# A change to a kernel

A Trainium2 kernel in raw Bass for eight cores. Each change is traced through the code before it is run; then its result is given, and at the end why.

## The inputs

From the reference program:

~~~python
kernel_name = 'mk_seq_preln_d1_jaxref_r8_b2f98b'
_drawn_inputs = setup_inputs
def setup_inputs(seed: int=0):
    np.random.seed(seed)
    _w = jnp.asarray
    def _L0_attn_setup():
        import jax, jax.numpy as jnp
        import numpy as np
        N_HEADS = 32
        ROPE_THETA = 10000.0
        def _rope_cos_sin(sl, head_dim, dtype):
            inv_freq = 1.0 / ROPE_THETA ** (jnp.arange(0, head_dim, 2, dtype=jnp.float32) / head_dim)
            pos = jnp.arange(sl, dtype=jnp.float32)
            freqs = pos[:, None] * inv_freq[None, :]
            emb = jnp.concatenate([freqs, freqs], axis=-1)
            return (jnp.cos(emb).astype(dtype), jnp.sin(emb).astype(dtype))
        def _rotate_half(x):
            h = x.shape[-1] // 2
            return jnp.concatenate([-x[..., h:], x[..., :h]], axis=-1)
        key = jax.random.key(seed)
        ks = jax.random.split(key, 5)
        bs, sl, hs = (2, 256, 512)
        scale = hs ** (-0.5)
        return {'hidden_states': jax.random.normal(ks[0], (bs, sl, hs), jnp.float32), 'wq': jax.random.normal(ks[1], (hs, hs), jnp.float32) * scale, 'wk': jax.random.normal(ks[2], (hs, hs), jnp.float32) * scale, 'wv': jax.random.normal(ks[3], (hs, hs), jnp.float32) * scale, 'wo': jax.random.normal(ks[4], (hs, hs), jnp.float32) * scale}
    _L0_attn_in = _L0_attn_setup()
    def _L0_ffn_setup():
        import jax, jax.numpy as jnp
        import numpy as np
        import math
        B, S, IN, OUT = (4, 256, 512, 512)
        E, R, K = (8, 64, 128)
        SCALE = 64.0 / 64.0
        MULTIPLIER = 1.0
        key = jax.random.key(seed)
        ks = jax.random.split(key, 6)
        return {'x': jax.random.normal(ks[0], (B, S, IN), jnp.float32), 'W_org': jax.random.normal(ks[1], (OUT, IN), jnp.float32) * 0.02, 'lora_down': jax.random.normal(ks[2], (E, IN, R), jnp.float32) * 0.02, 'lora_up': jax.random.normal(ks[3], (E, R, OUT), jnp.float32) * 0.02, 'lora_keys': jax.random.normal(ks[4], (E, K), jnp.float32), 'Wq': jax.random.normal(ks[5], (K, IN), jnp.float32) * 0.02}
    _L0_ffn_in = _L0_ffn_setup()
    _d = {'L0_attn_hidden_states': _L0_attn_in['hidden_states'], 'L0_attn_wq': _L0_attn_in['wq'], 'L0_attn_wk': _L0_attn_in['wk'], 'L0_attn_wv': _L0_attn_in['wv'], 'L0_attn_wo': _L0_attn_in['wo'], 'L0_ffn_W_org': _L0_ffn_in['W_org'], 'L0_ffn_lora_down': _L0_ffn_in['lora_down'], 'L0_ffn_lora_up': _L0_ffn_in['lora_up'], 'L0_ffn_lora_keys': _L0_ffn_in['lora_keys'], 'L0_ffn_Wq': _L0_ffn_in['Wq']}
    _x0 = _d['L0_attn_hidden_states']
    _d['L0_attn_hidden_states'] = jax.random.normal(jax.random.fold_in(jax.random.key(seed), 1), (2, 1024, 512), dtype=_x0.dtype)
    del _x0
    return _d
def setup_inputs(seed=0):
    import zlib
    import numpy as np
    out = dict(_drawn_inputs(seed))
    spreads = {}
    factors = {'L0_ffn_lora_keys': 23.6, 'L0_ffn_Wq': 27.221}
    for name, (base, spread) in spreads.items():
        noise = np.random.default_rng([zlib.crc32(name.encode()), seed]).standard_normal(out[name].shape)
        drawn = base * np.exp(spread * noise) if base else spread * noise
        out[name] = jnp.asarray(drawn.astype(out[name].dtype))
    for name, factor in factors.items():
        out[name] = (out[name] * factor).astype(out[name].dtype)
    return out
~~~

## The kernel

This version passes the check below. Parts that the changes do not touch are left out, as marked.

~~~python
from contextlib import ExitStack
import concourse.bass as bass
from concourse import mybir
ALU = mybir.AluOpType
ACT = mybir.ActivationFunctionType
AX = mybir.AxisListType
F32 = mybir.dt.float32
F32R = mybir.dt.float32r
BF16 = mybir.dt.bfloat16
P = 128
CORES = 8
HEADS = 32
THETA = 10000.0
EPS = 1e-5
EXPERTS, RANK, KEY = 8, 64, 128
EARLY_BLOCKS = {1: [(0, 0)], 2: [(0, 1)], 3: [(1, 0)], 4: [(1, 1)], 9: [(0, 2)], 10: [(1, 2)], 11: [(2, 0), (2, 1)]}
DMA = 16
def wait(eng, sem, value):
    if value > 0:
        eng.wait_ge(sem, value)
class Sizes:
    def __init__(s, seq, dim):
        s.S, s.D = seq, dim
        s.HD = dim // HEADS
        s.HALF = s.HD // 2
        s.DC = dim // P
        s.CT = 512
        s.NC = seq // s.CT
        s.TT = s.CT // P
        s.KT = seq // P
        s.SG = HEADS // 16
        s.NU = 2 * s.SG
        s.GH = 4
        s.G = HEADS // s.GH
        s.ROWS = 6 * s.HD
        s.ER = EXPERTS * RANK // P
Q_RUNS = [(0, 3), (0, 2), (0, 1)]
K_PARTS = [(0, 3), (1, 2), (2, 1)]
# ... lines 39 to 44 stand in the diff
    return pe.matmul(out, a_lo, b_hi, start=False, stop=last, **how)
NEWTON_STEPS = 4
def rsqrt_newton(dve, small, s_step, base, s_sqrt, roots):
    v, h, t, r = small
    dve.wait_ge(s_sqrt, roots)
# ... lines 50 to 57 left out
class Stacks:
    def __init__(s, nc, z, sb, sem):
        s.z = z
        s.q = [sb(f"q_stack{n}", [P, z.NC, z.GH, z.CT], BF16) for n in range(2)]
        s.k = [sb(f"k_stack{n}", [P, z.NC, z.GH, z.CT], BF16) for n in range(2)]
        s.s_loaded = [[sem(f"stack_loaded{n}_{qc}") for qc in range(z.NC)] for n in range(RING)]
        s.s_qk = sem("scores_ready")
        s.s_ones = sem("k_stack_ones_ready")
        s.s_put = [sem(f"parts_stored{n}") for n in range(5)]
        s.parts = {n: nc.dram_tensor(f"{n}_parts", [z.NC * z.G, 3, 2, z.HALF, z.GH, z.CT], BF16,
                                     kind="Internal").ap() for n in "qk"}
    def third(s, sb):
        z = s.z
        s.q.append(sb("q_stack2", [P, z.NC, z.GH, z.CT], BF16))
        s.k.append(sb("k_stack2", [P, z.NC, z.GH, z.CT], BF16))
    def load(s, sp, g, tc):
        z, par = s.z, g % RING
        own_q, own_k = (s.parts[n][g + tc * z.G].rearrange("s f e h t -> (s f e) (h t)") for n in "qk")
        row = 0
        for part, n in Q_RUNS:
            sp.dma_start(s.q[par][row:row + z.HD * n, tc].rearrange("p h t -> p (h t)"),
                         own_q[z.HD * part:z.HD * (part + n)]).then_inc(s.s_loaded[par][tc], DMA)
            row += z.HD * n
        row = 0
        for part, times in K_PARTS:
            src = own_k[z.HD * part:z.HD * (part + 1)].rearrange("(a p) t -> a p t", a=1)
# ... lines 84 to 91 stand in the diff
    def __init__(s, nc, z, c, stacks, sb, sem):
        s.z, s.c, s.stacks = z, c, stacks
        s.ROWS = MP * z.GH * z.TT
        s.top = sb("row_max", [P, 2, z.NC, z.GH, z.TT], F32)
        s.top2 = sb("row_max_early_keys", [P, 2, z.GH, z.TT], F32)
        s.neg = sb("neg_parts", [P, z.NC, MP, z.GH, z.TT], BF16)
        s.rows = [sb(f"neg_rows{n}", [s.ROWS, P], BF16) for n in range(z.NC)]
# ... lines 99 to 103 left out
        def tiles(qc):
            for qt in range(z.TT):
                for kc in range(qc + 1):
                    width = z.CT if kc < qc else (qt + 1) * P
                    n = z.CT // width
                    for h in range(0, z.GH, n):
                        yield qc, qt, kc, width, h, min(n, z.GH - h)
        whole = [("tile", g, t) for g in range(z.G) for qc in range(z.NC) for t in tiles(qc)]
        last = {(g, t[0]): k for k, (kind, g, t) in enumerate(whole)}
        s.items, s.turn_at = [], {}
        for k, item in enumerate(whole):
            s.items.append(item)
            s.items += [("turn",) + key for key, at in last.items()
                        if k == min(at + (2 if key == (0, z.NC - 1) else 5), len(whole) - 1)]
        for k, (kind, g, what) in enumerate(s.items):
            if kind == "turn":
                s.turn_at[g, what] = k
# ... lines 121 to 123 left out
        s.before = s.turn_at[0, z.NC - 1] + 1
        s.until = [s.last_tile[min(g + 2, z.G - 1), 0 if g + 2 < z.G else z.NC - 1] + 1 for g in range(z.G)]
        for g in range(3):
            s.until[g] = s.before + (s.until[2] - s.before) * (g + 1) // 3
        s.until[z.G - 2:] = [len(s.items)] * 2
    def slot(s, g, step):
        lo, hi = s.until[g - 1] if g else s.before, s.until[g]
# ... lines 131 to 133 left out
    def fill(s, pe, banks, lo, hi):
        z = s.z
        for k in range(lo, hi):
            kind, g, what = s.items[k]
            par, bank = g % RING, banks[k % 3]
            wait(pe, s.s_taken, k - 2)
            if kind == "turn":
                pe.wait_ge(s.s_neg, MP * (z.NC * g + what + 1))
                pe.transpose(bank[0:s.ROWS, 0:P // 2].bitcast(BF16), s.neg[:, what].rearrange("p s h t -> p (s h t)"),
# ... lines 143 to 145 left out
            if k in s.first_tiles:
                s.stacks.loaded(pe, g, qc)
            for j in range(heads):
                mm = pe.matmul(bank[:, j * width:(j + 1) * width], s.stacks.q[par][0:z.ROWS, qc, h0 + j, qt * P:(qt + 1) * P],
                               s.stacks.k[par][0:z.ROWS, kc, h0 + j, 0:width],
# ... lines 151 to 156 left out
    def negate(s, dve, g, qc):
        base = MP * (s.z.NC * g + qc)
        m = s.top[:, g % 2, qc].rearrange("p h t -> p (h t)")
        part = [s.neg[:, qc, n].rearrange("p h t -> p (h t)") for n in range(MP)]
        dve.tensor_scalar(part[0], m, -1.0, None, ALU.mult).then_inc(s.s_neg, 1)
        dve.wait_ge(s.s_neg, base + 1)
        dve.scalar_tensor_tensor(out=part[1], in0=m, scalar=-1.0, in1=part[0],
                                 op0=ALU.mult, op1=ALU.subtract).then_inc(s.s_neg, 1)
    def take(s, dve, banks, lo, hi):
        z = s.z
        for k in range(lo, hi):
# ... lines 168 to 170 left out
            if kind == "turn":
                wait(dve, s.s_rows[what], DMA * g)
                dve.tensor_copy(s.rows[what][:, :], bank[0:s.ROWS, 0:P // 2].bitcast(BF16)).then_inc(s.s_taken, 1)
                continue
            qc, qt, kc, width, h, heads = what
            to = (s.top2[:, par] if kc < qc else s.top[:, par, qc])[:, h:h + heads, qt]
# ... lines 177 to 185 left out
    def turns_before(s, g, step, steps, lag=2):
        at = g * steps + step - lag
# ... lines 188 to 190 left out
    def load_rows(s, act, g, qc):
        act.wait_ge(s.s_taken, s.turn_at[g, qc] + 1)
        act.dma_start(s.stacks.q[g % RING][s.z.ROWS:s.z.ROWS + MP, qc], s.rows[qc][:, :]).then_inc(s.s_rows[qc], DMA)
class Values:
    def __init__(s, z, sb, sem):
        s.z = z
        s.all = sb("values", [P, z.NC, z.G, z.TT, z.GH * z.HD], F32)
        s.group = [sb(f"v_group{n}", [P, z.KT, z.GH, 2 * z.HD], F32) for n in range(2)]
        s.s_ones = sem("v_ones_ready")
        s.s_projected = sem("v_projected")
        s.s_stored = sem("v_stored")
        s.s_group = sem("v_group_chunk_ready")
    def copy(s, pool, g, chunk):
        z = s.z
        to = s.group[g % 2][:, chunk * z.TT:(chunk + 1) * z.TT, :, 0:z.HD]
        pool.tensor_copy(to.rearrange("p t h f -> p (t h) f"),
                         s.all[:, chunk, g].rearrange("p t (h f) -> p (t h) f", f=z.HD)).then_inc(s.s_group, 1)
    def residual(s):
        return s.all[:, :, :, :, :].rearrange("p c g t f -> p (c g t f)").rearrange("p (n d) -> p n d", n=s.z.KT)
class Finish:
    def __init__(s, nc, z, c, sb, sem):
        s.z, s.c = z, c
        s.LAST = z.G // 2 - 1
# ... lines 214 to 238 left out
    def rows_out(s, sp, g):
        sp.wait_ge(s.s_raw, s.z.NC * (g + 1))
        sp.dma_start(s.bounce[g].rearrange("h r t -> (h r) t"),
                     s.raw[:, :, :].rearrange("p c t -> p (c t)")).then_inc(s.s_bounce, DMA)
    def sums_in(s, sp, g):
        z = s.z
        sp.wait_ge(s.s_bounce, DMA * (g + 1))
        wait(sp, s.s_back, DMA * g)
        sp.dma_start(s.sums[:, :], s.bounce[g][:, z.HD].rearrange("h (x y) -> h x y", x=P // z.GH)).then_inc(s.s_sums, DMA)
    def rows_in(s, sp, g):
        z, half = s.z, 64 * (g % 2)
        sp.wait_ge(s.s_bounce, DMA * (g + 1))
        wait(sp, s.s_div, g // 2)
        sp.dma_start(s.num[half:half + 64, :], s.bounce[g][:, 0:z.HD]).then_inc(s.s_num, DMA)
    def invert(s, dve, g):
        dve.wait_ge(s.s_sums, DMA * (g + 1))
        dve.reciprocal(s.sums[:, :], s.sums[:, :]).then_inc(s.s_inv, 1)
    def inverse_out(s, sp, g):
        sp.wait_ge(s.s_inv, g + 1)
        sp.dma_start(s.inverse[g].rearrange("h (x y) -> h x y", x=P // s.z.GH), s.sums[:, :]).then_inc(s.s_back, DMA)
    def inverse_in(s, sp, g):
        z, half = s.z, 64 * (g % 2)
        sp.wait_ge(s.s_back, DMA * (g + 1))
        one = s.inverse[g:g + 1].rearrange("a h t -> h a t").broadcast_to([z.GH, z.HD, z.S])
        sp.dma_start(s.inv[half:half + 64, :], one).then_inc(s.s_spread, DMA)
    def divide(s, eng, pair):
        eng.wait_ge(s.s_num, DMA * (2 * pair + 2))
        eng.wait_ge(s.s_spread, DMA * (2 * pair + 2))
        wait(eng, s.s_lo, pair)
        eng.tensor_tensor(s.attn[:, :], s.num[:, :], s.inv[:, :], ALU.mult).then_inc(s.s_div, 1)
    def upper(s, eng, copy, pair):
        eng.wait_ge(s.s_div, pair + 1)
        copy(s.hi[:, pair, :], s.attn[:, :]).then_inc(s.s_hi, 1)
    def lower(s, eng, pair):
        eng.wait_ge(s.s_hi, pair + 1)
        eng.tensor_tensor(s.lo[:, pair, :], s.attn[:, :], s.hi[:, pair, :].bitcast(F32), ALU.subtract).then_inc(s.s_lo, 1)
    def divide_first(s, dve):
        dve.wait_ge(s.s_num, DMA * (s.z.G - 1))
        dve.wait_ge(s.s_spread, DMA * (s.z.G - 1))
        dve.wait_ge(s.s_lo, s.LAST)
        dve.tensor_tensor(s.attn[0:64, :], s.num[0:64, :], s.inv[0:64, :], ALU.mult).then_inc(s.s_div, 1)
    def upper_first(s, dve):
        dve.wait_ge(s.s_div, s.LAST + 1)
        dve.tensor_copy(s.hi[0:64, s.LAST, :], s.attn[0:64, :]).then_inc(s.s_hi, 1)
    def lower_first(s, dve):
        dve.wait_ge(s.s_hi, s.LAST + 1)
        dve.tensor_tensor(s.lo[0:64, s.LAST, :], s.attn[0:64, :], s.hi[0:64, s.LAST, :].bitcast(F32),
                          ALU.subtract).then_inc(s.s_lo, 1)
# ... lines 287 to 292 left out
    def divide_last(s, dve, chunk, bank):
        z = s.z
        rows = bank[:, :].rearrange("p (t h r) -> p t h r", t=z.TT, h=z.GH)
        dve.wait_ge(s.s_turned, chunk + 1)
        dve.reciprocal(s.inv_last[:, :, :], rows[:, :, :, z.HD]).then_inc(s.s_inv_last, 1)
        dve.wait_ge(s.s_inv_last, chunk + 1)
        wait(dve, s.s_rows, chunk)
        each = s.inv_last[:, :, :].rearrange("p t (h a) -> p (t h) a", a=1).broadcast_to([P, z.TT * z.GH, z.HD])
        dve.tensor_tensor(s.attn_last[:, :, :, :].rearrange("p t h f -> p (t h) f"),
                          rows[:, :, :, 0:z.HD].rearrange("p t h f -> p (t h) f"), each, ALU.mult).then_inc(s.s_last, 1)
# ... lines 303 to 308 left out
    def cols(s, chunk):
        return slice(chunk * s.z.CT, (chunk + 1) * s.z.CT)
    def upper_last(s, eng, copy, chunk, bank):
        eng.wait_ge(s.s_rows, chunk + 1)
        copy(s.hi[64:, s.LAST, s.cols(chunk)], bank[64:, :]).then_inc(s.s_hi, 1)
    def lower_last(s, dve, chunk, bank):
        cols = s.cols(chunk)
        dve.wait_ge(s.s_hi, s.LAST + chunk + 2)
        dve.tensor_tensor(s.lo[64:, s.LAST, cols], bank[64:, :], s.hi[64:, s.LAST, cols].bitcast(F32),
                          ALU.subtract).then_inc(s.s_lo, 1)
def project_tile(pe, z, c, finish, bank, n, blocks):
    cols = slice(n * P, (n + 1) * P)
    for k in blocks:
        pe.wait_ge(finish.s_lo, k + 1 + (n // z.TT + 1 if k == finish.LAST else 0))
        mm = exact_product(pe, bank, finish.hi[:, k, cols], finish.lo[:, k, cols], c["wo_hi"][:, k], c["wo_lo"][:, k],
                           k == 0, k == finish.LAST, skip_group_check=True)
    return mm
def layer_kernel(nc, z, x, w_in, rope, w_o, w_org, down_t, up, keys_t, wq, out):
    with ExitStack() as keep:
        def sb(name, shape, dt):
            return keep.enter_context(nc.sbuf_tensor(name, shape, dt))
        def sem(name):
            return keep.enter_context(nc.semaphore(name))
# ... lines 332 to 335 left out
            "s_const": sem("constants_ready"),
            "s_weights": sem("weights_loaded"),
            "s_residual": sem("residual_loaded"),
        }
        stacks = Stacks(nc, z, sb, sem)
        row_max = RowMax(nc, z, c, stacks, sb, sem)
        values = Values(z, sb, sem)
        block = keep.enter_context(nc.Block())
        project_phase(nc, z, c, x, w_in, rope, stacks, row_max, values, block, sem)
        stacks.third(sb)
        for name, blocks, width in (("wo", z.DC, z.D), ("down", z.ER, z.D), ("w_org", 1, z.D), ("up", z.ER, P),
                                    ("wq", 1, z.D), ("keys", 1, EXPERTS)):
            c[name] = sb(name, [P, blocks, width], F32)
        for name in ("wo", "down"):
            for half in ("hi", "lo"):
                c[f"{name}_{half}"] = sb(f"{name}_{half}", [P, z.DC, z.D], F32R)
        finish = Finish(nc, z, c, sb, sem)
        pairs = [keep.enter_context(nc.psum_tensor(f"bank_pair{n}", [P, 2, z.CT], F32)) for n in range(2)]
        singles = [keep.enter_context(nc.psum_tensor(f"bank{n}", [P, z.CT], F32)) for n in range(4, 8)]
        attention_phase(nc, z, c, x, (w_o, down_t, w_org, up, wq, keys_t), stacks, row_max, values, finish, pairs, singles, block, sem)
        banks = [pair[:, n] for pair in pairs for n in range(2)] + [bank[:, :] for bank in singles]
        ffn_phase(nc, z, c, values, finish, banks, out, block, sem)
def project_phase(nc, z, c, x, w_in, rope, stacks, row_max, values, block, sem):
    NU = z.NU
    QKC = 2 * z.D
    with ExitStack() as ctx:
        def sb(name, shape, dt):
            return ctx.enter_context(nc.sbuf_tensor(name, shape, dt))
        xin = [stacks.q[i][:, :, :, :].rearrange("p c h t -> p (c h t)").bitcast(F32).rearrange("p (t d) -> p t d", t=z.TT)
               for i in range(z.NC)]
        xn = stacks.k[0][:, :, :, :].rearrange("p c h t -> p (c h t)").bitcast(F32).rearrange("p (t d) -> p t d", t=z.TT)
        xhi = sb("xhi", [P, z.NC, z.DC, z.CT], F32R)
        whi = sb("whi", [P, z.DC, 3 * z.D], F32R)
        wlo = sb("wlo", [P, z.DC, 3 * z.D], F32R)
        xlo = sb("xlo", [P, z.NC, z.DC, z.CT], F32R)
        table = sb("table", [P, z.NC, 2, z.CT], F32)
        wraw = [sb(f"w_in{k}", [P, 3 * z.D], F32) for k in range(z.DC)]
# ... lines 373 to 379 stand in the diff
        prod = sb("prod", [P, 2, 4, z.CT], F32)
        rot = sb("rot", [P, 2, 2, z.CT], F32)
        pu = ctx.enter_context(nc.psum_tensor("pu", [P, 2, 2, z.CT], F32))
        pv = ctx.enter_context(nc.psum_tensor("pv", [P, z.D], F32))
        pt = ctx.enter_context(nc.psum_tensor("pt", [P, 2, z.DC, P], F32))
        spare = ctx.enter_context(nc.psum_tensor("spare_bank", [P, z.CT], F32))
# ... lines 386 to 393 left out
        s_xn = sem("xn_ready")
        s_tr = sem("transposed")
        s_xhi = sem("xhi_ready")
        s_xlo = sem("xlo_ready")
        s_unit = sem("unit_projected")
        s_v, s_vout = values.s_projected, values.s_stored
        s_prod = sem("products_ready")
        s_rot = sem("rotated")
        s_p1 = sem("part1_ready")
# ... lines 403 to 408 stand in the diff
        SECTIONS = [slice(n * z.D, (n + 1) * z.D) for n in range(3)]
        UNITS = [(i, u) for first in range(z.SG) for i in range(z.NC) for u in range(first, NU, z.SG)]
        LAST = len(UNITS) - 1
        SOON = NU - 1
# ... lines 413 to 420 stand in the diff
        def store_part(eng, n, part):
# ... lines 422 to 430 stand in the diff
                for t in range(z.TT):
                    row = i * z.CT + t * P
                    sp.dma_start(xin[i][:, t, :], x[row:row + P, :]).then_inc(s_x[i][t], DMA)
            def load_w(n):
                for k in range(z.DC):
                    sp.dma_start(wraw[k][:, SECTIONS[n]], w_in[k * P:(k + 1) * P, SECTIONS[n]]).then_inc(s_wraw[n], DMA)
            def load_table(i):
                sp.dma_start(table[:, i], rope[i]).then_inc(s_table[i], DMA)
# ... lines 439 to 449 stand in the diff
            load_x(0)
            load_w(0)
            load_table(0)
            load_w(1)
# ... lines 454 to 477 stand in the diff
            bank = pu[:, 1, t - 2] if i == 0 else (spare, pv)[t - 2][:, :]
            return bank.rearrange("p (k t) -> p k t", k=z.DC)
        def x_tile(buf, i, t):
            return buf[:, i, :, t * P:(t + 1) * P]
        @block.gpsimd
        def _(pool):
# ... lines 484 to 492 left out
            def rotate(n):
                pr, ro = prod[:, n % 2], rot[:, n % 2]
                wait(pool, s_p1, n - 1)
                wait(pool, s_rest, n - 1)
                pool.wait_ge(s_prod, 2 * n + 1)
                pool.tensor_tensor(ro[:, 0], pr[:, 0], pr[:, 1], ALU.subtract).then_inc(s_rot, 1)
                pool.wait_ge(s_prod, 2 * n + 2)
                pool.tensor_tensor(ro[:, 1], pr[:, 2], pr[:, 3], ALU.add).then_inc(s_rot, 1)
            def rest_of(n):
# ... lines 502 to 520 stand in the diff
                    rest_of(n - 1)
                if n == SOON:
# ... lines 523 to 531 stand in the diff
        @block.scalar
        def _(act):
            def root(i):
                act.wait_ge(s_ln, LN_STEPS * i + 3)
                act.activation(small[:, 1], small[:, 0], ACT.Sqrt, scale=0.25).then_inc(s_sqrt, 1)
            def upper(i, t):
                act.wait_ge(s_tr, z.TT * i + t + 1)
# ... lines 539 to 544 stand in the diff
                    act.wait_ge(s_wlo[2], n - 1)
                act.wait_ge(s_rot, 2 * n + 2)
# ... lines 547 to 553 stand in the diff
            def store_v(n):
                act.wait_ge(s_v, n + 1)
                act.copy(values.all[:, n // z.TT, :, n % z.TT, :], v_bank(n).rearrange("p (g f) -> p g f", g=z.G)).then_inc(s_vout, 1)
            def whole_hi(n, blocks=range(z.DC)):
                act.wait_ge(s_wraw[n], DMA * z.DC)
                for k in blocks:
                    act.copy(whi[:, k, SECTIONS[n]], wraw[k][:, SECTIONS[n]]).then_inc(s_whi, 1)
            root(0)
            whole_hi(0, range(2))
            for t in range(z.TT):
                upper(0, t)
                if t < 2:
                    whole_hi(0, [t + 2])
            whole_hi(1)
# ... lines 568 to 577 stand in the diff
                    part2(n)
                store_first_part(n)
# ... lines 580 to 586 stand in the diff
            def ln_stats(i):
                base = LN_STEPS * i
                for t in range(z.TT):
                    dve.wait_ge(s_x[i][t], DMA)
                    ins = dve.bn_stats(stats[:, t, :], xin[i][:, t, :])
# ... lines 592 to 598 left out
            def ln_apply(i):
                rsqrt_newton(dve, [small[:, n] for n in range(4)], s_ln, LN_STEPS * i + 3, s_sqrt, i + 1)
                wait(dve, s_tr, z.TT * i)
                for t in range(z.TT):
                    dve.tensor_scalar(xn[:, t, :], xin[i][:, t, :], mv[:, t, 0:1], small[:, 3, t:t + 1],
                                      ALU.subtract, ALU.mult).then_inc(s_xn, 1)
            def lower(i, t):
                dve.wait_ge(s_xhi, z.TT * i + t + 1)
                dve.tensor_tensor(x_tile(xlo, i, t), turned(i, t), x_tile(xhi, i, t).bitcast(F32),
                                  ALU.subtract).then_inc(s_xlo, 1)
            def products(n):
                i, to = UNITS[n][0], prod[:, n % 2]
                a, b = pu[:, n % 2, 0, :], pu[:, n % 2, 1, :]
                dve.wait_ge(s_unit, n + 1)
                wait(dve, s_rot, 2 * n - 2)
                dve.tensor_tensor(to[:, 0], a, table[:, i, 0], ALU.mult)
                dve.tensor_tensor(to[:, 1], b, table[:, i, 1], ALU.mult).then_inc(s_prod, 1)
                dve.tensor_tensor(to[:, 2], b, table[:, i, 0], ALU.mult)
                dve.tensor_tensor(to[:, 3], a, table[:, i, 1], ALU.mult).then_inc(s_prod, 1)
# ... lines 618 to 623 left out
            dve.wait_ge(s_table[0], DMA)
            products(0)
            for t in range(z.TT):
                lower(1, t)
            for n in range(1, len(UNITS)):
                if n == 2:
                    dve.wait_ge(s_table[1], DMA)
# ... lines 631 to 641 stand in the diff
            pe.wait_ge(c["s_const"], 3)
            def transpose(i, t):
                pe.wait_ge(s_xn, z.TT * i + t + 1)
                wait(pe, s_xlo, i * min(t + 1, 2))
                for k in range(z.DC):
                    mm = pe.transpose(turned(i, t)[:, k, :], xn[:, t, k * P:(k + 1) * P], c["ident"][:, :])
                mm.then_inc(s_tr, 1)
# ... lines 649 to 659 left out
            def unit(n):
                i, u = UNITS[n]
                wait(pe, s_prod, 2 * n - 2)
                if n == z.NC:
                    pe.wait_ge(s_xlo, z.KT)
                for half in range(2):
                    col = slice(u * 2 * P + half * P, u * 2 * P + (half + 1) * P)
                    if n == 0 and half == 0:
                        mm = first_half_unit(pu[:, 0, 0, :], col)
                        continue
                    for k in range(z.DC):
                        if n < 2 and half == 0:
                            pe.wait_ge(s_wlo[n], k + 1)
                        mm = exact_product(pe, pu[:, n % 2, half, :], whi[:, k, col], wlo[:, k, col],
                                           xhi[:, i, k], xlo[:, i, k], k == 0, k == z.DC - 1)
                mm.then_inc(s_unit, 1)
            def project_v(n, k):
                i, t = divmod(n, z.TT)
                if k == 0 and 0 < n < len(v_banks):
                    pe.wait_ge(s_prod, 2 * (LAST + (n - 1) // 2))
                elif k == 0 and n:
# ... lines 681 to 687 left out
            def fill_maxima(lo, hi):
                for k in range(lo, hi):
                    if k == 0:
                        pe.wait_ge(s_xlo, z.KT)
                    row_max.fill(pe, max_banks, k, k + 1)
# ... lines 693 to 695 left out
            for n in range(len(UNITS)):
                unit(n)
                if n == 1:
                    for t in range(z.TT):
                        transpose(1, t)
            for cut in range(CUTS):
                project_v(cut // z.DC, cut % z.DC)
                fill_maxima(MAX_CUTS[cut], MAX_CUTS[cut + 1])
            fill_maxima(MAX_CUTS[-1], row_max.before)
def attention_phase(nc, z, c, x, weights, stacks, row_max, values, finish, st, singles, block, sem):
    STEPS = [(qc, kb) for qc in range(z.NC) for kb in range(z.TT * (qc + 1))]
    NS = len(STEPS)
    LAG = 2
    PROBS_PAD = 5632
    MASKED = [s for s, (qc, kb) in enumerate(STEPS) if kb >= z.TT * qc]
    WEIGHTS = ("wo", "down", "w_org", "up", "wq", "keys")
    def q0(step):
        qc, kb = STEPS[step]
        return max(0, kb - z.TT * qc) * P
    with ExitStack() as ctx:
        def sb(name, shape, dt):
            return ctx.enter_context(nc.sbuf_tensor(name, shape, dt))
        qs, ks = stacks.q, stacks.k
        sb("probs_home", [P, PROBS_PAD], mybir.dt.uint8)
        probs = [sb(f"probs{n}", [P, z.GH, z.CT], F32) for n in range(RING)]
        vg = values.group
        po, *max_banks = singles
        early = [max_banks[2], max_banks[0], max_banks[1]]
        turned = early[2]
        s_qk = stacks.s_qk
# ... lines 726 to 732 left out
        PAIRS_AHEAD = z.G // 2 - 2
        def evacuate(eng, copy, g, qc):
            eng.wait_ge(s_pv, NS * g + (z.TT if qc == 0 else NS))
            wait(eng, finish.s_bounce, DMA * g)
            copy(finish.raw[:, qc, :], po[:, :]).then_inc(finish.s_raw, 1)
# ... lines 738 to 745 stand in the diff
                last_reader = NS - 1 if tc else NS - 1 - z.TT
                wait(sp, s_qk, 2 * (NS * (g - RING) + last_reader + 1))
                stacks.load(sp, g, tc)
            def load_residual():
# ... lines 750 to 758 stand in the diff
                    for name, src in zip(WEIGHTS, weights):
                        sp.dma_start(c[name][:, :, :], src.rearrange("(a p) n -> p a n", p=P)).then_inc(c["s_weights"], DMA)
                if 1 < g < z.G - 1:
                    finish.inverse_out(sp, g - 2)
                if g > 0:
# ... lines 764 to 772 left out
                if g + 3 < z.G:
                    load_stacks(g + 3, 0)
# ... lines 775 to 778 left out
        @block.gpsimd
        def _(pool):
            def mask(g, step):
                pool.wait_ge(s_exp, 2 * (NS * g + step) + 2)
                t = probs[step % RING][:, :, 0:P]
                pool.affine_select(out=t, in_=t, compare_op=ALU.is_ge, fill=0.0, base=0,
                                   pattern=[[0, z.GH], [1, P]], channel_multiplier=-1).then_inc(s_mask, 1)
            def split_rest(name, k):
                pool.wait_ge(s_hi, pieces.index((name, k)) + 1)
                pool.tensor_tensor(c[name + "_lo"][:, k], c[name][:, k], c[name + "_hi"][:, k].bitcast(F32),
                                   ALU.subtract).then_inc(s_lo, 1)
            pool.wait_ge(values.s_projected, z.KT)
            pool.wait_ge(values.s_group, z.NC)
            pool.memset(stacks.k[2][z.ROWS:, :, :, :], 1.0).then_inc(stacks.s_ones, 1)
            pool.wait_ge(stacks.s_ones, 3)
            for g in range(z.G):
                pair = (g - 4) // 2
                for step in range(NS):
                    if step in MASKED:
                        mask(g, step)
                    if step == 3 and g + 1 < z.G:
                        wait(pool, s_pv, NS * g)
                        for chunk in range(z.NC):
                            values.copy(pool, g + 1, chunk)
# ... lines 803 to 809 left out
        @block.scalar
        def _(act):
            def exps(g, step, pair):
                n = NS * g + step
                w = z.CT - q0(step)
                wait(act, s_pv, n - RING + 1)
                act.wait_ge(s_qk, 2 * n + pair + 1)
                act.activation(probs[step % RING][:, 2 * pair:2 * pair + 2, 0:w], st[pair][:, :, 0:w],
                               ACT.Exp, scale=z.HD ** -0.5).then_inc(s_exp, 1)
            for g in range(z.G):
                pair = (g - 4) // 2
                for step in range(NS):
                    if step == z.TT + LAG and g < z.G - 1:
                        evacuate(act, act.copy, g, 0)
                    exps(g, step, 0)
                    if step == LAG and 0 < g < z.G - 1:
                        evacuate(act, act.copy, g - 1, 1)
                    exps(g, step, 1)
                    for key in row_max.turns_before(g, step, NS):
                        row_max.load_rows(act, *key)
                    if step == 5 and g % 2 == 0 and 0 <= pair < PAIRS_AHEAD:
                        finish.upper(act, act.copy, pair)
                    if step == 3 and g in SPLIT:
                        act.wait_ge(c["s_weights"], DMA * len(WEIGHTS))
                        for name, k in SPLIT[g]:
                            act.copy(c[name + "_hi"][:, k], c[name][:, k]).then_inc(s_hi, 1)
# ... lines 836 to 856 left out
        def _(pe):
            def scores(g, step, pair):
                n = NS * g + step
                qc, kb = STEPS[step]
                if kb == 0 and pair == 0:
                    pe.wait_ge(row_max.s_rows[qc], DMA * (g + 1))
                wait(pe, s_exp, 2 * n + pair - 1)
# ... lines 864 to 868 left out
            def weigh(g, step):
# ... lines 870 to 874 left out
                if kb == 0:
                    wait(pe, finish.s_raw, z.NC * g + qc)
                    if qc == 0:
                        pe.wait_ge(values.s_group, z.NC * (g + 1))
# ... lines 879 to 883 left out
            def fill_up(step):
# ... lines 885 to 888 left out
                for n, k in EARLY_BLOCKS.get(step, ()):
                    if k == 0:
                        pe.wait_ge(row_max.s_taken, len(row_max.items))
                        if early[n] is turned:
                            pe.wait_ge(finish.s_lo, finish.LAST + 2)
                    project_tile(pe, z, c, finish, early[n][:, :], n, [k])
            pe.wait_ge(values.s_ones, 2)
            pe.wait_ge(stacks.s_ones, 2)
            pe.wait_ge(values.s_stored, z.KT)
            for g in range(z.G):
                for step in range(NS):
                    lo, hi = row_max.slot(g, step)
                    a, d = lo + (hi - lo + 3) // 4, hi - (hi - lo) // 4
                    if g == 2 and step == 0:
                        pe.wait_ge(stacks.s_ones, 3)
# ... lines 904 to 916 left out
def ffn_phase(nc, z, c, values, finish, bank, out, block, sem):
# ... lines 918 to 923 left out
    with ExitStack() as ctx:
        def sb(name, shape, dt):
            return ctx.enter_context(nc.sbuf_tensor(name, shape, dt))
# ... lines 927 to 945 left out
        py = [bank[n] for n in (7, 5, 6, 4, 2, 3, 0, 1)]
# ... lines 947 to 953 left out
        s_ones = sem("ones_set")
# ... lines 955 to 958 left out
        s_xn = sem("xn2_ready")
        s_tr = sem("transposed2")
# ... lines 961 to 987 left out
        def _(sp):
            for n in range(z.NC):
                sp.wait_ge(s_o[n], 1)
                sp.dma_start(out[:, HALVES[n]], ot[:, n, :]).then_inc(s_out, DMA)
            sp.wait_ge(s_out, DMA * z.NC)
        @block.gpsimd
        def _(pool):
            pool.memset(ones[:, :], 1.0).then_inc(s_ones, 1)
        @block.scalar
        def _(act):
# ... lines 998 to 1000 left out
            def keep(n):
                act.wait_ge(s_tr, n + 1)
                act.copy(tile(xt_hi, n), turns[n % BT]).then_inc(s_xhi, 1)
# ... lines 1004 to 1009 left out
            for n in range(NT - 1):
# ... lines 1011 to 1015 left out
                if n == LATE - 1:
                    act.wait_ge(s_ones, 1)
# ... lines 1018 to 1023 left out
            for k in range(ER):
                act.activation(up_hi[:, k], c["up"][:, k], ACT.Copy, scale=coeff[:, k:k + 1]).then_inc(s_uhi, 1)
            for k in range(z.DC):
                act.wait_ge(s_turned, k + 1)
                act.copy(wf_hi[:, k], pw[k]).then_inc(s_whi, 1)
            act.wait_ge(s_final, 2)
            act.copy(ot[:, 1, :], pout[1]).then_inc(s_o[1], 1)
        @block.vector
        def _(dve):
# ... lines 1033 to 1048 left out
            def normalize(n):
                wait(dve, s_tr, n - BT + 1)
                dve.tensor_scalar(xn[:, n % BT, :], row_tile(n), mv[:, n, 0:1], small[:, 3, n:n + 1],
                                  ALU.subtract, ALU.mult).then_inc(s_xn, 1)
            def lower(n):
# ... lines 1054 to 1056 left out
                dve.tensor_tensor(tile(xt_lo, n), turns[n % BT], tile(xt_hi, n).bitcast(F32),
                                  ALU.subtract).then_inc(s_xlo, 1)
            finish.divide_last(dve, 1, turned)
            dve.wait_ge(c["s_residual"], DMA)
# ... lines 1061 to 1099 left out
            for half in range(2):
                rows = slice(RANK * half, RANK * (half + 1))
                dve.tensor_scalar(coeff[rows, :], spread[rows, 0:EXPERTS].rearrange("p (k r) -> p k r", r=2)[:, :, half],
                                  inverse[rows, :], None, ALU.mult).then_inc(s_gv, 1)
            dve.wait_ge(s_gv, 7)
            for k in range(ER):
                dve.wait_ge(s_uhi, k + 1)
                dve.scalar_tensor_tensor(out=up_lo[:, k], in0=c["up"][:, k], scalar=coeff[:, k:k + 1],
                                         in1=up_hi[:, k].bitcast(F32), op0=ALU.mult, op1=ALU.subtract).then_inc(s_ulo, 1)
# ... lines 1109 to 1111 left out
            for k in range(z.DC):
                cols = slice(k * P, (k + 1) * P)
                dve.tensor_tensor(w_t[:, cols], pd[:, cols], c["w_org"][:, 0, cols], ALU.add).then_inc(s_sum, 1)
            for k in range(z.DC):
                dve.wait_ge(s_whi, k + 1)
                dve.tensor_tensor(wf_lo[:, k], pw[k], wf_hi[:, k].bitcast(F32), ALU.subtract).then_inc(s_wlo, 1)
# ... lines 1118 to 1120 left out
        def _(pe):
# ... lines 1122 to 1126 left out
            def transpose(n):
                pe.wait_ge(s_xn, n + 1)
                wait(pe, s_xlo, n - BT + 1)
                for k in range(z.DC):
                    mm = pe.transpose(turns[n % BT][:, k, :], xn[:, n % BT, k * P:(k + 1) * P], c["ident"][:, :])
                mm.then_inc(s_tr, 1)
            def turn_residual(n):
                chunk, at = n // z.TT, n % z.TT * P
# ... lines 1135 to 1142 left out
            pe.wait_ge(s_ones, 1)
# ... lines 1144 to 1155 left out
            for n in range(LATE, NT):
                pe.wait_ge(s_xn, n + 1)
# ... lines 1158 to 1186 left out
def _rotation_tables(z):
# ... lines 1188 to 1191 left out
    rows = np.tile(np.repeat(both.transpose(2, 0, 1), z.GH, axis=0), (4, 1, 1))
    return np.ascontiguousarray(rows.reshape(P, 2, z.NC, z.CT).transpose(2, 0, 1, 3))
def kernel(L0_attn_hidden_states, L0_attn_wq, L0_attn_wk, L0_attn_wv, L0_attn_wo, L0_ffn_W_org,
# ... lines 1195 to 1205 left out
    def core_arrays(core):
        batch, block = divmod(core, per_batch)
# ... lines 1208 to 1231 left out
~~~

## The check

Each version is built for the chip and then run in the instruction-level simulator with its race detector on. The run must end, and the outputs must be finite and agree with the reference within bounds. A version can fail by a data race, a semaphore race, a deadlock, NaN or inf, wrong values, a read of memory that it has not written, or a refusal by the build. The simulator fills memory that was never written with NaN and refuses most reads of bytes that still belong to an earlier tile.

## Change 1, to the kernel above

~~~diff
--- before.py
+++ after.py
@@ -39,6 +39,8 @@
 STACK_LOADS = len(Q_RUNS) + len(K_PARTS)
 MP = 2
 RING = 3
+DIRECT_ROWS = [[(0, 48, 80), (16, 64), (32,)], [(0, 16, 32), (48, 64), (80,)]]
+DIRECT_COPIES = 2 * sum(len(rows) for parts in DIRECT_ROWS for rows in parts)
 def exact_product(pe, out, a_hi, a_lo, b_hi, b_lo, first, last, **how):
     pe.matmul(out, a_hi, b_hi, start=first, stop=False, **how)
     pe.matmul(out, a_hi, b_lo, start=False, stop=False, **how)
@@ -84,8 +86,16 @@
             sp.dma_start(s.k[par][row:row + z.HD * times, tc].rearrange("p h t -> p (h t)"),
                          src.broadcast_to([times, z.HD, z.GH * z.CT])).then_inc(s.s_loaded[par][tc], DMA)
             row += z.HD * times
+    def copy_part(s, eng, which, tc, part, rows):
+        to = (s.q, s.k)[which][0]
+        for row in DIRECT_ROWS[which][part]:
+            for half in range(2):
+                at = row + half * s.z.HALF
+                eng.dma_start(to[at:at + s.z.HALF, tc].rearrange("p h t -> p (h t)"),
+                              rows[:, half, :]).then_inc(s.s_loaded[0][tc], DMA)
     def loaded(s, eng, g, tc):
-        eng.wait_ge(s.s_loaded[g % RING][tc], DMA * STACK_LOADS * (g // RING + 1))
+        first = DIRECT_COPIES if g % RING == 0 else STACK_LOADS
+        eng.wait_ge(s.s_loaded[g % RING][tc], DMA * (first + STACK_LOADS * (g // RING)))
 class RowMax:
     AHEAD = 11
     SPREAD = [0, 4, 7, 10, 12, 17, 21, 25, 29, 33, 36, 38, 40]
@@ -373,7 +383,7 @@
         parts = [sb(f"parts{n}", [P, 3, 2, z.CT], BF16) for n in range(2)]
         parts += [wraw[k][:, :].bitcast(BF16).rearrange("p (n e t) -> p n e t", n=3, e=2) for k in range(1, z.DC)]
         HOMES = len(parts)
-        rest = wraw[0][:, 0:2 * z.CT].rearrange("p (e t) -> p e t", e=2)
+        rests = [wraw[0][:, 0:2 * z.CT].rearrange("p (e t) -> p e t", e=2), sb("rest_odd", [P, 2, z.CT], F32)]
         stats = sb("stats", [P, z.TT, 6], F32)
         mv = sb("mv", [P, z.TT, 2], F32)
         small = sb("small", [P, 4, z.TT], F32)
@@ -403,6 +413,7 @@
         s_rest = sem("rest_ready")
         s_p2 = sem("part2_ready")
         s_p3 = sem("part3_ready")
+        s_p3_late = sem("late_part3_ready")
         s_put = stacks.s_put
         s_setup = sem("pool_setup")
         LN_STEPS = 3 + NEWTON_STEPS
@@ -413,8 +424,10 @@
         POOL_PART3 = LAST - 1
         V_BLOCKS = {1: [1], 2: [2], 3: [3, 0]}
         CUTS = z.KT * z.DC
-        EARLY_CUTS = CUTS // 4
-        MAX_CUTS = [(row_max.turn_at[0, 0] - 5) * max(0, n - EARLY_CUTS) // (CUTS - EARLY_CUTS) for n in range(CUTS + 1)]
+        EARLY_CUTS = CUTS // 8
+        MAX_CUTS = [row_max.before * max(0, n - EARLY_CUTS) // (CUTS - EARLY_CUTS) for n in range(CUTS + 1)]
+        DIRECT = NU
+        GROUP_ROWS = P // z.GH
         v_banks = [pv[:, :]] + [pu[:, n // 2, n % 2, :] for n in range(4)]
         def v_bank(n):
             return v_banks[n % len(v_banks)]
@@ -422,9 +435,15 @@
             i, u = UNITS[n]
             to = stacks.parts["qk"[u // z.SG]]
             g = i * z.G + u % z.SG * z.GH
+            skip = 1 if n < DIRECT else 0
             for half in range(2):
-                dst = to[g:g + z.GH, part, half].rearrange("g e h t -> g (e h) t")
-                eng.dma_start(dst, parts[n % HOMES][:, part, half, :]).then_inc(s_put[n % HOMES], DMA)
+                dst = to[g + skip:g + z.GH, part, half].rearrange("g e h t -> g (e h) t")
+                eng.dma_start(dst, parts[n % HOMES][skip * GROUP_ROWS:, part, half, :]).then_inc(s_put[n % HOMES], DMA)
+        def part3_done(eng, n):
+            if n >= POOL_PART3:
+                eng.wait_ge(s_p3_late, n - POOL_PART3 + 1)
+            elif n >= 0:
+                eng.wait_ge(s_p3, n + 1)
         @block.sync
         def _(sp):
             def load_x(i):
@@ -439,11 +458,20 @@
             def store_parts(n):
                 sp.wait_ge(s_p2, n + 1)
                 store_part(sp, n, 1)
-                sp.wait_ge(s_p3, n + 1)
+                part3_done(sp, n)
                 store_part(sp, n, 2)
+            def copy_first_group(n):
+                i, u = UNITS[n]
+                ready = (s_p1, s_p2, s_p3)
+                for part in range(3):
+                    sp.wait_ge(ready[part], n + 1)
+                    if u < z.SG:
+                        sp.wait_ge(s_xn, z.TT)
+                    else:
+                        sp.wait_ge(s_tr, z.KT)
+                    stacks.copy_part(sp, u // z.SG, i, part, parts[n % HOMES][0:GROUP_ROWS, part])
             def load_first_stacks(g, tc):
                 sp.wait_ge(s_xn, z.KT)
-                sp.wait_ge(s_tr, z.KT)
                 for n in range(NU // z.SG * tc, NU // z.SG * (tc + 1)):
                     sp.wait_ge(s_put[n % HOMES], 6 * DMA * (n // HOMES + 1))
                 stacks.load(sp, g, tc)
@@ -454,24 +482,25 @@
             load_x(1)
             load_table(1)
             load_w(2)
-            for n in range(NU - 1):
-                store_parts(n)
-            load_first_stacks(0, 0)
-            store_parts(NU - 1)
-            load_first_stacks(0, 1)
-            store_parts(NU)
+            copy_first_group(0)
+            store_parts(0)
+            for n in range(1, DIRECT):
+                copy_first_group(n)
+            store_parts(1)
+            store_parts(2)
             load_first_stacks(1, 0)
-            store_parts(NU + 1)
+            store_parts(3)
+            store_parts(4)
             load_first_stacks(1, 1)
-            for n in range(NU + 2, len(UNITS)):
-                store_parts(n)
+            store_parts(5)
         def split_rest(eng, n, k):
             cols = SECTIONS[n]
             eng.wait_ge(s_whi, n * z.DC + k + 1)
             eng.tensor_tensor(wlo[:, k, cols], wraw[k][:, cols], whi[:, k, cols].bitcast(F32), ALU.subtract).then_inc(s_wlo[n], 1)
         def part3(eng, n):
             eng.wait_ge(s_p2, n + 1)
-            eng.tensor_tensor(parts[n % HOMES][:, 2], rest[:, :, :], parts[n % HOMES][:, 1], ALU.subtract).then_inc(s_p3, 1)
+            eng.tensor_tensor(parts[n % HOMES][:, 2], rests[n % 2][:, :, :], parts[n % HOMES][:, 1],
+                              ALU.subtract).then_inc(s_p3_late if n >= POOL_PART3 else s_p3, 1)
         def turned(i, t):
             if t < 2:
                 return pt[:, t]
@@ -502,19 +531,14 @@
                 if n == 0:
                     for section in range(2):
                         pool.wait_ge(s_wlo[section], z.DC)
-                wait(pool, s_p3, n)
+                part3_done(pool, n - 2)
                 pool.wait_ge(s_p1, n + 1)
-                pool.tensor_tensor(rest[:, :, :], rot[:, n % 2], parts[n % HOMES][:, 0], ALU.subtract).then_inc(s_rest, 1)
+                pool.tensor_tensor(rests[n % 2][:, :, :], rot[:, n % 2], parts[n % HOMES][:, 0], ALU.subtract).then_inc(s_rest, 1)
                 if n >= POOL_PART3:
                     part3(pool, n)
             for n in range(2):
                 for k in range(z.DC):
                     split_rest(pool, n, k)
-            for n in range(2):
-                pool.memset(values.group[n][:, :, :, z.HD:], 1.0).then_inc(values.s_ones, 1)
-            pool.wait_ge(values.s_ones, 2)
-            pool.memset(stacks.k[1][z.ROWS:, :, :, :], 1.0).then_inc(stacks.s_ones, 1)
-            pool.wait_ge(stacks.s_ones, 1)
             for n in range(len(UNITS)):
                 rotate(n)
                 if n and n - 1 != SOON:
@@ -523,9 +547,13 @@
                     rest_of(n)
             rest_of(LAST)
             pool.wait_ge(s_tr, z.KT)
-            pool.wait_ge(s_p3, len(UNITS))
-            pool.memset(stacks.k[0][z.ROWS:, :, :, :], 1.0).then_inc(stacks.s_ones, 1)
-            pool.wait_ge(stacks.s_ones, 2)
+            part3_done(pool, LAST)
+            for n in range(2):
+                pool.memset(values.group[n][:, :, :, z.HD:], 1.0).then_inc(values.s_ones, 1)
+            pool.wait_ge(values.s_ones, 2)
+            for n in range(2):
+                pool.memset(stacks.k[n][z.ROWS:, :, :, :], 1.0).then_inc(stacks.s_ones, 1)
+                pool.wait_ge(stacks.s_ones, n + 1)
             for chunk in range(z.NC):
                 pool.wait_ge(s_vout, z.TT * (chunk + 1))
                 values.copy(pool, 0, chunk)
@@ -539,6 +567,8 @@
                 act.copy(x_tile(xhi, i, t), turned(i, t)).then_inc(s_xhi, 1)
             def part1(n):
                 wait(act, s_put[n % HOMES], 6 * DMA * (n // HOMES))
+                if HOMES <= n < HOMES + DIRECT:
+                    stacks.loaded(act, 0, UNITS[n - HOMES][0])
                 if 2 <= n < HOMES:
                     for section in range(2):
                         act.wait_ge(s_wlo[section], z.DC)
@@ -547,7 +577,7 @@
                 act.copy(parts[n % HOMES][:, 0], rot[:, n % 2]).then_inc(s_p1, 1)
             def part2(n):
                 act.wait_ge(s_rest, n + 1)
-                act.copy(parts[n % HOMES][:, 1], rest[:, :, :]).then_inc(s_p2, 1)
+                act.copy(parts[n % HOMES][:, 1], rests[n % 2][:, :, :]).then_inc(s_p2, 1)
             def store_first_part(n):
                 act.wait_ge(s_p1, n + 1)
                 store_part(act, n, 0)
@@ -568,10 +598,10 @@
             root(1)
             whole_hi(2)
             for n in range(len(UNITS)):
-                part1(n)
                 if n == 0:
                     for t in range(z.TT):
                         upper(1, t)
+                part1(n)
                 if n and n - 1 != SOON:
                     part2(n - 1)
                 if n == SOON:
@@ -580,7 +610,8 @@
             part2(LAST)
             for n in range(z.KT):
                 store_v(n)
-            row_max.load_rows(act, 0, 0)
+                if n == z.KT - 3:
+                    row_max.load_rows(act, 0, 0)
             row_max.load_rows(act, 0, 1)
         @block.vector
         def _(dve):
@@ -631,11 +662,10 @@
                 products(n)
                 for k in V_BLOCKS.get(n, ()):
                     split_rest(dve, 2, k)
-                if 2 <= n <= SOON or n > SOON + 2:
+                if 2 <= n <= SOON + 1 or n > SOON + 2:
                     part3(dve, n - 2)
-                if n == SOON:
+                if n == SOON + 1:
                     part3(dve, n - 1)
-                    part3(dve, n)
             row_max.take(dve, max_banks, 0, row_max.before)
         @block.tensor
         def _(pe):
@@ -738,8 +768,6 @@
         @block.sync
         def _(sp):
             def load_stacks(g, tc):
-                if g == 2:
-                    sp.wait_ge(values.s_projected, z.KT)
                 if g == z.G // 2:
                     for n in range(z.NU, 2 * z.NU):
                         sp.wait_ge(stacks.s_put[n % len(stacks.s_put)], 6 * DMA * (n // len(stacks.s_put) + 1))
@@ -750,9 +778,7 @@
                 sp.wait_ge(values.s_group, z.NC * z.G)
                 sp.dma_start(values.residual(), x.rearrange("(t p) d -> p t d", p=P)).then_inc(c["s_residual"], DMA)
             for g in range(z.G):
-                if g == 0:
-                    load_stacks(2, 0)
-                if g + 2 < z.G:
+                if 0 < g < z.G - 2:
                     load_stacks(g + 2, 1)
                 if g == 0:
                     sp.wait_ge(row_max.s_rows[1], DMA)
~~~

### Trace

**1. The diff, in order.**
- Constants: `DIRECT_ROWS`, and `DIRECT_COPIES` = 2·(6+6) = 24.
- `copy_part`: SBUF to SBUF copies from a parts home into `s.q[0]` or `s.k[0]`. `loaded` takes a new base count.
- `rest` becomes `rests`, a view of `wraw[0]` plus a new tensor `rest_odd`.
- New semaphore `s_p3_late`, new `MAX_CUTS`, `DIRECT`, `GROUP_ROWS`.
- `store_part` skips group 0 for n < 4. `part3_done` and `copy_first_group` are new.
- Sync order is rewritten. `part3` and `rest_of` use two rest buffers.
- Pool memsets move to the end. `part1` gains a `loaded` wait. `upper(1, t)` moves ahead of `part1(0)`, and `load_rows` moves earlier.
- Vector part3 calls shift. Attention drops a wait and the g = 0 loads.

**2. Sizes.** Sequence 1024 and width 512 give HD=16, HALF=8, DC=4, NC=2, TT=4, KT=8, SG=2, NU=4, GH=4, G=8, ROWS=96. This agrees with NS = 4+8 = 12 and with the keys up to 11 in `EARLY_BLOCKS`. UNITS = (0,0),(0,2),(1,0),(1,2),(0,1),(0,3),(1,1),(1,3). HOMES=5, SOON=3, LAST=7, POOL_PART3=6.

**3. Direct copy layout.** Q runs put part 0 at rows 0, 48, 80, part 1 at 16, 64 and part 2 at 32. K puts part 0 at 0, 16, 32, part 1 at 48, 64 and part 2 at 80. Both match `DIRECT_ROWS`. Source rows 0:32 are (e h) and the destination is 8 partitions of 4·512, so the element order agrees. One column chunk gets 12 q copies and 12 k copies, 24·16 = 384, which `loaded` waits for. Group 3 waits for 384+96. Closed.

**4. Aliases of the destinations.** `q[0]` holds `xin[0]`; is it still read? `sp.wait_ge(s_xn, z.TT)` follows the last normalisation of chunk 0. `k[0]` holds `xn`; `sp.wait_ge(s_tr, z.KT)` follows its last transpose. For group 1, `q[1]` holds `xin[1]` and `s_xn` ≥ 8 covers it; `k[1]` aliases nothing, so dropping the `s_tr` wait there is harmless.

**5. Home reuse.** `part1(5)` overwrites home 0. It waits for `s_put[0]` ≥ 96 and for all 24 copies of chunk 0. `part1(7)` waits for chunk 1, where unit 2 belongs. Readers by DMA are covered.

**6. Rest buffers.** `rest_of(2)` writes `rests[0]` after `s_p3` ≥ 1. `rest_of(7)` needs `s_p3` ≥ 6, and vector issues p3(5) in trip 7. Vector trips give 2:p3(0), 3:p3(1), 4:p3(2) and p3(3), 6:p3(4), 7:p3(5); Pool adds units 6 and 7 on `s_p3_late`. `rests[0]` covers sections 0 and 1 of `wraw[0]`, and `rest_of(0)` waits for both `s_wlo` counts. Closed.

**7. Could the project phase cycle?** `upper(1, t)` needs `transpose(1, t)`, which PE issues after unit 1; unit 1 needs no part1. `part1(6)` needs `s_put[1]`, hence `store_parts(1)` behind copies 1 to 3, which need p3(3); vector issues that in trip 4, before anything that needs `part1(6)`. No cycle there.

**8. Sync stores.** The new list stores parts 1 and 2 of units 0, 1, 2, 3, 4, 5. The removed loop `for n in range(NU + 2, len(UNITS))` stored units 6 and 7, and no added line does. At g = 4, `load_stacks` waits on `s_put[n % 5]` ≥ 192 for n = 5, 6, 7. `s_put[1]` gets 96 from unit 1 and only 32 from the scalar part-0 store of unit 6, so 128. That wait is never met.

**9. Attention loads.** Previously g = 0 issued `load_stacks(2, 0)` and, through `if g + 2 < z.G`, `load_stacks(2, 1)`. Now the condition is `0 < g`, and nothing loads group 2. It cannot be loaded in the project phase either, because `stacks.third(sb)` runs after it. `loaded(pe, 2, 0)` wants 96 on `s_loaded[2][0]`. The next load of that slot is group 5, and it waits for `s_qk` from group 2's scores. This closes a cycle: a certain deadlock, earlier than that of step 8, if the kernel gets as far as running.

**10. Does `rest_odd` fit?** It adds [P, 2, 512] F32 = 4096 bytes per partition. Live bytes in `project_phase`:
- stacks, 4·8192: 32768
- row max, 256+128+128+512: 1024
- `values.all` 16384 and groups 2·4096: 24576
- `xhi` and `xlo`: 32768
- `whi` and `wlo`: 49152
- `table`: 8192
- `wraw`, 4·6144: 24576
- two parts: 12288
- `prod` 16384 and `rot` 8192: 24576
- stats, mv, small: 96+32+64 = 192

The sum before the change is 210112, and with an fp32 identity of 512 it is 210624. The Trainium skill's SBUF page gives 224 KiB active less 16 KiB of descriptor scratch, about 208 KiB = 212992. The old total fits with about 2.3 KiB spare. The new one is 214208 without any constant and 214720 with the identity, 1216 to 1728 bytes over.

**11. Can something shrink to pay for it?** The old `rest` was a view of `wraw[0]`, so dropping it returns nothing. All the tensors above are held by `keep` or `ctx` through the phase, and no other declaration changes. The hidden declarations can only add. The doubt left is whether this build keeps the 16 KiB scratch. The attention phase, at roughly 211 KB from its visible tensors, also sits just under 212992, in line with that limit.

**12. Weighing.** The allocation of `rest_odd` and the tensors after it happens at build, before any instruction runs, so an overflow is met first. If the limit were larger, the unloaded group 2 would stop the run on every schedule. The steps above found no data or semaphore race ahead of those. The forecast is a refusal for SBUF space, with deadlock as the alternative.

Verdict before the run: the build refuses it (chance of passing: 2 in 100).

### Result

The version deadlocked.

~~~text
DeadlockException: Deadlock detected!
simulate(): machine quiescent with 57 timeline(s) still parked — deadlock:
  core 0 I-1192: parked on SemWait { wait: SyncWait { sync_type: semaphore, id: 109, ant_name: Some("scores_ready"), wait_mode: sem_ge_imm, wait_value: Some(24), wait_reg: None }, receive_overhead_ns: 0 }
  core 0 I-1366: parked on SemWait { wait: SyncWait { sync_type: semaphore, id: 172, ant_name: Some("exp_done"), wait_mode: sem_ge_imm, wait_value: Some(22), wait_reg: None }, receive_overhead_ns: 35 }
  core 0 I-1587: parked on SemWait { wait: SyncWait { sync_type: semaphore, id: 174, ant_name: Some("pv_done"), wait_mode: sem_ge_imm, wait_value: Some(8), wait_reg: None }, receive_overhead_ns: 4 }
[cut]
~~~

## Trying a fix

Step 9 found this fault. In group 0, `scores_ready` 24 is the load of group 3, chunk 1; `exp_done` 22 fits the mask and `pv_done` 8 the exponentials of step 10. The tensor engine likely stops at group 2's first tile. Step 8's missing stores are mended too. The message is cut.

~~~diff
--- before.py
+++ after.py
@@ -494,4 +494,6 @@
             load_first_stacks(1, 1)
             store_parts(5)
+            store_parts(6)
+            store_parts(7)
         def split_rest(eng, n, k):
             cols = SECTIONS[n]
@@ -769,4 +771,6 @@
         def _(sp):
             def load_stacks(g, tc):
+                if g == 2:
+                    sp.wait_ge(values.s_projected, z.KT)
                 if g == z.G // 2:
                     for n in range(z.NU, 2 * z.NU):
@@ -779,5 +783,7 @@
                 sp.dma_start(values.residual(), x.rearrange("(t p) d -> p t d", p=P)).then_inc(c["s_residual"], DMA)
             for g in range(z.G):
-                if 0 < g < z.G - 2:
+                if g == 0:
+                    load_stacks(2, 0)
+                if g + 2 < z.G:
                     load_stacks(g + 2, 1)
                 if g == 0:
~~~

Both chunks of group 2 now bring the 96 counts that `loaded` asks for, and the `s_projected` wait keeps them off `xhi`, which the third stacks likely overlie. Units 6 and 7 bring `s_put[1]` and `s_put[2]` to 192 for group 4. No bytes are added and no cycle appears, since the projections need neither load. The remaining risk is a race, in the direct copies or the moved tensors, that the deadlock hid. Chance of passing: 77 in 100.

The patched version passed the check.

The pass confirms that group 2's loads and the stores of units 6 and 7 close the run; it proves none of the three hunks alone, and the patched version was not run on a chip. That the tensor engine stops at group 2's first tile, and that the third stacks overlie `xhi`, were guesses, marked likely. This is a cure. It takes back all three of the change's edits to the attention phase's Sync code: the dropped `s_projected` wait, the dropped `load_stacks(2, 0)` and the bound `0 < g`. It adds the two missing stores and keeps the direct copies, the second rest buffer and the other reordering.

## Why change 1 failed

The rule comes from the code: a semaphore wait is met only by increments that some line issues. Before the change, `if g == 0: load_stacks(2, 0)` and `if g + 2 < z.G` issued the first ones of slot 2. The change deletes the one and bounds the other by `0 < g`, so no load of group 2 is left, and `loaded` still asks for 96 counts per chunk. The printed part of the message shows three waits that fit a stopped tensor engine; it does not show the tensor engine's own wait. The stop falls in group 0 because the row-max look-ahead reads group 2 early: `before` = 42, `until[0]` = 42+(171−42)//3 = 85, and group 2's first tile is item 79.

The second fault follows the same rule, for `s_put[1]` and `s_put[2]`. A chip would hang too.

The trace in hindsight. Step 9 held the cause. Steps 10 to 12 ranked a space refusal above it. Step 10's sum, 214208 bytes, took the skill's figure of about 208 KiB as this build's limit. The build accepted the version, so that limit did not bind here; 214208 still fits the 229376 active bytes. Step 11 took a total just below 212992 as a sign of where the build's limit lies, which such a total cannot show. A guessed limit was ranked over a wait with no producer.

Step 9 also left the place of the stop loose. Sync is parked on group 3's load, before it comes to group 5's, because `fill` reads group 2 during group 0; `until` shows it.

Step 8's second fault is real in the code, but the failing run stopped before it. The patched version carries both mends at once, so no run showed the second fault alone.

To carry over. When a change moves or re-bounds a loop of loads or stores, list every transfer it must issue (here each group and chunk, and each unit and part) and match each to its waiters, look-ahead readers included. A certain missing producer outranks a space overflow that depends on an assumed limit.
